# A change to a kernel

A Trainium2 kernel in raw Bass. Each change is traced through the code before it is run; then its result is given, and at the end why.

## The inputs

From the reference program:

~~~python
kernel_name = 'mk_gps_d1_gnn_r16_95bb1b'
~~~

The reference program's inputs, by name, type and shape:

~~~text
x: float32 [3125, 256]
src: int32 [100000]
dst: int32 [100000]
edge_attr_16: float32 [100000, 16]
L0_gnn_W_l: float32 [256, 256]
L0_gnn_b_l: float32 [256]
L0_gnn_W_r: float32 [256, 256]
L0_gnn_b_r: float32 [256]
L0_gnn_W_e: float32 [256, 16]
L0_gnn_att: float32 [4, 64]
L0_gnn_bias: float32 [256]
L0_mix_Wq: float32 [4, 256, 256]
L0_mix_Wk: float32 [4, 256, 256]
L0_mix_Wv: float32 [4, 256, 256]
L0_mix_Wo: float32 [4, 256, 256]
L0_mix_bo: float32 [4, 256]
L0_mix_ln1_g: float32 [4, 256]
L0_mix_ln1_b: float32 [4, 256]
L0_mix_W1: float32 [4, 256, 1024]
L0_mix_b1: float32 [4, 1024]
L0_mix_W2: float32 [4, 1024, 256]
L0_mix_b2: float32 [4, 256]
L0_mix_ln2_g: float32 [4, 256]
L0_mix_ln2_b: float32 [4, 256]
L0_ffn_Wr: float32 [256, 8]
L0_ffn_W1s: float32 [256, 1024]
L0_ffn_b1s: float32 [1024]
L0_ffn_W2s: float32 [1024, 256]
L0_ffn_b2s: float32 [256]
L0_ffn_W1p: float32 [8, 256, 1024]
L0_ffn_b1p: float32 [8, 1024]
L0_ffn_W2p: float32 [8, 1024, 256]
L0_ffn_b2p: float32 [8, 256]
~~~

## The kernel

This version passes the check below. Parts that the changes do not touch are left out, as marked.

~~~python
from contextlib import ExitStack
import numpy as np
import concourse.bass as bass
from concourse import mybir
F32 = mybir.dt.float32
I32 = mybir.dt.int32
U32 = mybir.dt.uint32
ALU = mybir.AluOpType
ACT = mybir.ActivationFunctionType
AX = mybir.AxisListType
N, D = 3125, 256
P = 125
NT = N // P
GT = 5
NG = NT // GT
# ... lines 16 to 21 left out
TE = 128
NTE = -(-E // TE)
NOWHERE = 1 << 20
WN = 112
NW = -(-N // WN)
GH = 4
HD = D // GH
GW = HD + 2
# ... lines 30 to 41 left out
ITEMS = 128 * CH
# ... lines 43 to 49 left out
WEIGH, SUM, ADD = 10, 11, 12
# ... lines 51 to 57 left out
EPS = 1e-5
# ... lines 59 to 74 left out
def layer_norm(v, s, tag, n, src, dst, st, mv, ve, rstd):
    v.sem_inc(s[tag + "_seen"], 1)
    for j in range(GT):
        v.bn_stats(st[:, j, :], src(j)).then_inc(s[tag + "_stats"], 1)
    v.wait_ge(s[tag + "_stats"], GT * n + GT)
    v.sem_inc(s[tag + "_seen"], 1)
    for j in range(GT):
        v.bn_aggr(mv[:, j, :], st[:, j, :]).then_inc(s[tag + "_aggr"], 1)
    v.wait_ge(s[tag + "_aggr"], GT * n + GT)
    v.tensor_scalar(ve[:, :], mv[:, :, 1], EPS, None, ALU.add).then_inc(s[tag + "_vareps"], 1)
    v.wait_ge(s[tag + "_rstd"], n + 1)
    for j in range(GT):
        v.tensor_scalar(dst(j), src(j), mv[:, j, 0:1], rstd[:, j:j + 1],
                        ALU.subtract, ALU.mult).then_inc(s[tag + "_out"], 1)
def rstd_side(p, s, tag, n, ve, rstd, mhalf):
    p.wait_ge(s[tag + "_vareps"], n + 1)
    p.tensor_tensor(rstd[:, :], ve[:, :], mhalf[:, :], ALU.pow).then_inc(s[tag + "_rstd"], 1)
def all_stats(v, s, tag, src, st, mv, ve, ready=None):
    for t in range(NT):
        if ready and t % GT == 0:
            ready(t // GT)
        v.bn_stats(st[:, t, :], src(t)).then_inc(s[tag + "_stats"], 1)
    v.wait_ge(s[tag + "_stats"], NT)
    for t in range(NT):
        v.bn_aggr(mv[:, t, :], st[:, t, :]).then_inc(s[tag + "_aggr"], 1)
    v.wait_ge(s[tag + "_aggr"], NT)
    v.tensor_scalar(ve[:, :], mv[:, :, 1], EPS, None, ALU.add).then_inc(s[tag + "_vareps"], 1)
    v.wait_ge(s[tag + "_rstd"], 1)
def normalised(v, s, tag, g, src, dst, mv, rstd):
    for t in range(g * GT, (g + 1) * GT):
        v.tensor_scalar(dst(t), src(t), mv[:, t, 0:1], rstd[:, t:t + 1], ALU.subtract, ALU.mult).then_inc(s[tag + "_out"], 1)
def row(x, g, j):
    return x[:, g * GT + j, :] if isinstance(g, int) else x[:, bass.ds(g * GT + j, 1), :].rearrange("p a d -> p (a d)")
def picked(a, l):
# ... lines 109 to 115 stand in the diff
        def ps(name, shape):
            return c.enter_context(nc.psum_tensor(name, shape, F32))
        KE = sb("m_ke", [P, NT, D])
        HT = sb("m_ht", [128, KC, N])
        H2 = sb("m_h2", [128, KC, GN])
        N2 = sb("m_n2", [P, GT, D])
        HID = sb("m_hid", [128, FC, GN])
        QE = sb("m_qe", [P, 2, GT, D])
        QH = HID[0:P, :, :].rearrange("p f n -> p (f n)")[:, 0:3 * GT * D].rearrange("p (g j d) -> p g j d", g=3, d=D)
        wqkv = sb("m_wqkv", [128, KC, 3 * D])
        wo = sb("m_wo", [128, KC, D])
        w1 = sb("m_w1", [128, KC, FF])
        w2 = sb("m_w2", [128, FC, D])
        ln2 = sb("m_ln2", [128, 2, KC])
        b1 = sb("m_b1", [128, FC])
        bias = sb("m_bias", [P, 2, D])
        ones = sb("m_ones", [128, 128])
        st = sb("m_st", [P, GT, 6])
        mv = sb("m_mv", [P, GT, 2])
# ... lines 135 to 144 stand in the diff
        qsum = sb("m_qsum", [P, NG, GT * MH])
        qrec = sb("m_qrec", [P, NG, GT * MH])
        KM = sb("m_kmax", [P, D])
        KG = sb("m_kgroup", [P, 2, D])
        KS = sb("m_ksum", [P, GT, D])
        KX = KS
        kcol = sb("m_kcol", [128, KC])
        kdiag = sb("m_kdiag", [128, KC, 128])
        KH = sb("m_kh", [128, KC, D])
        KB = sb("m_kb", [128, KC, D])
        CT = sb("m_ct", [128, KC, 128])
        rk = sb("m_rk", [128, KC])
        MO = sb("m_mo", [128, KC, D])
        pH = ps("m_pH", [128, 4, 512])
# ... lines 159 to 161 left out
        block = c.enter_context(nc.Block())
# ... lines 163 to 179 left out
        def _(sp):
            def load_ln1(l):
                sp.dma_start(ln1[:, 0, :], picked(w["ln1_g"], l)).then_inc(s["m_ln1_w"], 16)
                sp.dma_start(ln1[:, 1, :], picked(w["ln1_b"], l)).then_inc(s["m_ln1_w"], 16)
# ... lines 184 to 195 left out
            sp.sem_inc(s["m_ln1_w"], 32)
# ... lines 197 to 201 left out
                load_attn(l + 1)
                sp.wait_ge(s["m_o_out"], PER_O * l + PER_O + 2)
                load_ff(l + 1)
            sp.wait_ge(s["m_ksums"], DEPTH)
            sp.wait_ge(s["m_xx"], 16 * NG)
            for g in range(NG):
                tiles = slice(g * GT, (g + 1) * GT)
                sp.dma_start(KE[:, tiles, :], xx_d[:, tiles, :]).then_inc(s[f"m_whole{g}"], 16)
            for g in range(NG):
                sp.wait_ge(s[f"m_whole{g}"], 16)
        @block.gpsimd
        def _(p):
            p.memset(mhalf[:, :], -0.5).then_inc(s["m_const"], 1)
            p.memset(ones[:, :], 1.0).then_inc(s["m_const"], 1)
# ... lines 216 to 223 stand in the diff
                rows = slice(g * GN, (g + 1) * GN) if isinstance(g, int) else bass.ds(g * GN, GN)
                p.dma_start(parts[:, 0, :, :], group(x, g)).then_inc(s["m_parts"], 16)
                p.dma_start(parts[:, 1, :, :], group(xn_d, g)).then_inc(s["m_parts"], 16)
                p.dma_start(parts[:, 2, :, :], sums_d[rows, :].rearrange("(t p) d -> p t d", p=P)).then_inc(s["m_parts"], 16)
            def summed(g, n):
                p.wait_ge(s["m_parts"], 48 * n + 48)
                p.sem_inc(s["m_seen"], 1)
                p.tensor_tensor(parts[:, 0, :, :], parts[:, 0, :, :], parts[:, 1, :, :], ALU.add).then_inc(s["m_sum"], 1)
                p.wait_ge(s["m_sum"], 2 * n + 1)
                p.tensor_tensor(parts[:, 0, :, :], parts[:, 0, :, :], parts[:, 2, :, :], ALU.add).then_inc(s["m_sum"], 1)
                p.wait_ge(s["m_sum"], 2 * n + 2)
                p.sem_inc(s["m_seen"], 1)
                p.dma_start(group(xx_d, g), parts[:, 0, :, :]).then_inc(s["m_xx"], 16)
            parts_of(0)
            p.wait_ge(s["m_zero"], 1)
            p.dma_start(xg_d.rearrange("(c p) d -> p c d", p=128),
                        zero[:, :].unsqueeze(1).broadcast_to([128, xg_d.shape[0] // 128, D])).then_inc(s["m_zeroed"], 16)
            def rstd_of(n):
                rstd_side(p, s, "m_ln", n, ve, rstd, mhalf[:, 0:GT])
            def next_parts(g):
                p.wait_ge(s["m_xx"], 16 * g)
                p.sem_inc(s["m_seen"], 1)
# ... lines 246 to 280 left out
        def _(pe):
            def cols(g, j):
                return slice((g * GT + j) * P, (g * GT + j + 1) * P) if isinstance(g, int) else bass.ds((g * GT + j) * P, P)
            def transposes(n, src, ready, count, outs):
# ... lines 285 to 287 left out
                for k in range(KC):
                    for j in range(GT):
                        ins = pe.transpose(pT[:, GT * k + j, 0:P], src(j)[:, k * 128:(k + 1) * 128], ident[0:P, 0:P])
# ... lines 291 to 302 left out
            def context(l, g, first, last, q_turned):
                pe.wait_ge(s["m_kexp"], NG * l + g + 1)
                for j in range(GT):
                    f, e = first and j == 0, last and j == GT - 1
                    n_, k_ = row(KK, g, j), row(KE, g, j)
# ... lines 308 to 354 left out
            with pe.Fori(0, DEPTH) as l:
                def ln1_turned(g):
                    transposes(PER_T * l + FILL_LN1[g], lambda j: row(KK, g, j), "m_ln_out", 50 * l + LN1_DONE[g], PER_O * l)
                def q_turned(g):
                    transposes(PER_T * l + FILL_Q[g], lambda j: queries(g)[:, j, :], "m_qn", NG * l + g + 1, PER_O * l)
                def k_max_turned():
                    pe.wait_ge(s["m_kmax"], l + 1)
                    for k in range(KC):
                        ins = pe.transpose(pO0[:, k * 128:k * 128 + P], KM[:, k * 128:(k + 1) * 128], ident[0:P, 0:P])
# ... lines 364 to 408 left out
                    pe.wait_ge(s["m_o_out"], PER_O * l + m + 1)
                    pe.matmul(pO[m], CT[:, m, :], wo[:, m, :], start=True, stop=True).then_inc(s["m_o_full"], 1)
                pe.wait_ge(s["m_o_out"], PER_O * l + 4)
                attn_out(l, 0, OUT_FIRST, 0)
                attn_out(l, 1, OUT_ATTN(0), 1)
                transposes(T2(l, 0), lambda j: N2[:, j, :], "m_ln_out", 50 * l + 45, PER_O * l + OUT_ATTN(0) + GT)
                pe.wait_ge(s["m_ff_w"], 16 * FF_DMAS * l + 16 * FF_DMAS)
                for g in range(NG - 1):
                    if g:
                        attn_out(l, g + 1, OUT_ATTN(g), 1)
                    hidden(l, g)
                    transposes(T2(l, g + 1), lambda j: N2[:, j, :], "m_ln_out", 50 * l + 10 * g + 50, PER_O * l + OUT_ATTN(g) + GT)
                    mlp_out(l, g, OUT_MLP(g), 0)
                hidden(l, NG - 1)
# ... lines 423 to 428 stand in the diff
                        u = NT * n + g * GT + j
                        a.wait_ge(s["m_kq_full"], TILES * l + u + 1)
                        a.activation(queries(g)[:, j, :] if n else row(KE, g, j), pH[0:P, ROWS_OF(u), 0:D], ACT.Copy).then_inc(s["m_kq_act"], 1)
                def q_exp(g):
                    a.wait_ge(s["m_qless"], NG * l + g + 1)
                    a.activation(queries(g), queries(g), ACT.Exp, scale=QK_SCALE).then_inc(s["m_qexp"], 1)
                def k_exp(g):
                    a.wait_ge(s["m_ksub"], NG * l + g + 1)
                    kg = KE[:, g * GT:(g + 1) * GT, :]
                    a.activation(kg, kg, ACT.Exp, scale=QK_SCALE).then_inc(s["m_kexp"], 1)
                for g in range(NG):
                    rows_out(0, g, range(GT))
                rows_out(1, 0, range(GT))
                rows_out(1, 1, (0, 1, 2, 3))
# ... lines 443 to 471 left out
        def _(v):
            def norm(n, src, dst):
                layer_norm(v, s, "m_ln", n, src, dst, st, mv, ve, rstd)
# ... lines 475 to 486 left out
            def q_less(l, g):
# ... lines 488 to 490 left out
                v.tensor_tensor(by_heads(queries(g)), by_heads(queries(g)), qmax[:, :].unsqueeze(2).broadcast_to([P, GT * MH, MD]),
                                ALU.subtract).then_inc(s["m_qless"], 1)
# ... lines 493 to 513 left out
                v.wait_ge(s["m_qexp"], NG * l + g + 1)
                v.tensor_reduce(qsum[:, g, :], by_heads(queries(g)), AX.X, ALU.add).then_inc(s["m_qsum"], 1)
                v.wait_ge(s["m_qsum"], NG * l + g + 1)
                v.reciprocal(qrec[:, g, :], qsum[:, g, :]).then_inc(s["m_qrec"], 1)
            def add_rows(l, g, base, parity, which, n):
                x = XS[:, g * GT:(g + 1) * GT, :] if isinstance(g, int) else XS[:, bass.ds(g * GT, GT), :]
                v.tensor_tensor(x, x, bias[:, which, :].unsqueeze(1).broadcast_to([P, GT, D]), ALU.add).then_inc(s["m_biased"], 1)
                v.wait_ge(s["m_biased"], 2 * NG * l + n + 1)
                v.sem_inc(s["m_bias_seen"], 1)
                for j in range(GT):
                    v.wait_ge(s["m_o_full"], PER_O * l + base + j + 1)
                    x = row(XS, g, j)
                    v.tensor_tensor(x, x, pO[(j + parity) % 2][0:P, :], ALU.add).then_inc(s["m_o_out"], 1)
            def norm_after(l, g, n, base, dst):
                v.wait_ge(s["m_o_out"], PER_O * l + base + GT + 2)
# ... lines 529 to 554 stand in the diff
                    out_transposed(PER_T * l + FILL_LN1[g], group_cols(g), ln1)
                def q_out(g):
                    out_transposed(PER_T * l + FILL_Q[g], group_cols(g))
                def k_less(g):
                    if g == 0:
                        v.wait_ge(s["m_kmax_rows"], l + 1)
                        v.sem_inc(s["m_k_seen"], 1)
                    kg = KE[:, g * GT:(g + 1) * GT, :]
                    v.tensor_tensor(kg, kg, pO0[0:P, 256:512].unsqueeze(1).broadcast_to([P, GT, D]), ALU.subtract).then_inc(s["m_ksub"], 1)
                ln1_out(0)
                ln1_out(1)
                v.wait_ge(s["m_o_out"], PER_O * l + 2)
                norm(2 * NG * l, lambda j: row(XS, NG - 1, j), lambda j: row(KK, NG - 1, j))
                ln1_out(2)
                ln1_out(3)
# ... lines 570 to 579 left out
                for k in range(KC):
                    v.tensor_scalar(kdiag[:, k, :], ident[:, :], kcol[:, k:k + 1], None, ALU.mult).then_inc(s["m_kdiag"], 1)
# ... lines 582 to 602 left out
                for k in range(KC):
                    v.tensor_scalar(KB[:, k, :], pH[:, 2, 0:D], ln1[:, 1, k:k + 1], None, ALU.mult).then_inc(s["m_kb"], 1)
                v.wait_ge(s["m_moment"], l + 1)
                v.wait_ge(s["m_kb"], KC * l + KC)
                v.sem_inc(s["m_k_seen"], 1)
                for k in range(KC):
                    v.scalar_tensor_tensor(out=KH[:, k, :], in0=pH[:, k, 0:D], scalar=ln1[:, 0, k:k + 1], in1=KB[:, k, :],
# ... lines 610 to 626 left out
                def whole(g, base):
                    v.wait_ge(s["m_o_out"], PER_O * l + base + GT + 2)
                    v.wait_ge(s[f"m_whole{g}"], 16)
                    x, rest = XS[:, g * GT:(g + 1) * GT, :], KE[:, g * GT:(g + 1) * GT, :]
                    v.tensor_tensor(x, x, rest, ALU.add).then_inc(s["m_added"], 1)
                    v.wait_ge(s["m_added"], g + 1)
                def ln1_after(g):
                    if last:
                        whole(g, OUT_MLP(g))
                    norm_after(l, g, 10 * l + 2 * g + 3, OUT_MLP(g), lambda j: row(KK, g, j))
# ... lines 637 to 641 left out
                    out_transposed(T2(l, g + 1), to_h2, ln2)
                    add_rows(l, g, OUT_MLP(g), 0, 1, 2 * g + 2)
                ff_group(0, True)
                if last:
                    for g in range(1, NG - 1):
                        ff_group(g, False)
                else:
                    with v.Fori(1, NG - 1) as g:
                        ff_group(g, False)
                ln1_after(NG - 2)
                add_rows(l, NG - 1, OUT_LAST, 1, 1, 2 * NG - 1)
                if last:
                    whole(NG - 1, OUT_LAST)
                    norm(2 * NG * DEPTH, lambda j: row(XS, NG - 1, j), lambda j: row(KK, NG - 1, j))
# ... lines 656 to 662 stand in the diff
        def kept(name, shape, dt=F32):
            return keep.enter_context(nc.sbuf_tensor(name, shape, dt))
        XRW = kept("g_xr", [128, NW, GD])
        SRCX = kept("g_srcx", [TE, ITEMS], I32)
        DLX = kept("g_dlx", [TE, ITEMS])
        WP = kept("g_wp", [1, ITEMS // IG], I32)
        attx = kept("g_attx", [128, GD])
        we = kept("g_we", [ED, GD])
        bias = kept("g_bias", [WN, D])
        with ExitStack() as c:
            XL = c.enter_context(nc.sbuf_tensor("p_xl", [WN, NW, GD], F32))
            XT = c.enter_context(nc.sbuf_tensor("p_xt", [128, KC, NW * WN], F32))
            wlr = c.enter_context(nc.sbuf_tensor("p_wlr", [128, KC, 2, GD], F32))
            blr = c.enter_context(nc.sbuf_tensor("p_blr", [WN, 2, GD], F32))
            attb = c.enter_context(nc.sbuf_tensor("p_attb", [128, D], F32))
            st = c.enter_context(nc.sbuf_tensor("p_st", [P, NT, 6], F32))
            mv = c.enter_context(nc.sbuf_tensor("p_mv", [P, NT, 2], F32))
# ... lines 680 to 685 stand in the diff
                return c.enter_context(nc.sbuf_tensor(name, shape, dt))
            ends_i = sb("i_ends_i", [NW, 2, NTE], I32)
            below = sb("i_below", [NW, 2, NTE])
            wbase = sb("i_wbase", [NW, 2])
            counts = sb("i_counts", [NW, 2])
            nitems = sb("i_nitems", [NW, 1])
            evens = sb("i_evens", [NW, NTE // 2 + 1])
            wide = sb("i_wide", [NW, 2, 128])
            one28 = sb("i_one28", [NW, 128])
            upto = sb("i_upto", [NW, NW])
            inum = sb("i_inum", [128, CH])
            lane = sb("i_lane", [128, NW])
            tab = sb("i_tab", [128, 3, NW])
            shift = sb("i_shift", [128, NW])
# ... lines 700 to 724 left out
            pN = c.enter_context(nc.psum_tensor("i_pN", [128, 512], F32))
            pX = [pT[0:TE, 4 * n, :] for n in range(2)]
            block = c.enter_context(nc.Block())
            @block.sync
            def _(sp):
                def x_group(q):
                    sp.dma_start(XS[:, q * GT:(q + 1) * GT, :], x[:, q * GT:(q + 1) * GT, :]).then_inc(s[f"p_x{q}"], 16)
# ... lines 732 to 776 left out
            def _(a):
                def x_group(q):
                    a.dma_start(XS[:, q * GT:(q + 1) * GT, :], x[:, q * GT:(q + 1) * GT, :]).then_inc(s[f"p_x{q}"], 16)
# ... lines 780 to 785 left out
                for q in range(NG):
                    a.wait_ge(s["p_t_full"], q + 1)
                    for k in range(KC):
                        ins = a.activation(XT[:, k, q * GN:(q + 1) * GN].rearrange("p (j n) -> p j n", j=GT), pT[:, GT * k:GT * k + GT, 0:P], ACT.Copy)
                    ins.then_inc(s["p_t_out"], 1)
                    a.wait_ge(s["p_ln_out"], GT * q + GT)
                    a.dma_start(xn_d[:, q * GT:(q + 1) * GT, :], XS[:, q * GT:(q + 1) * GT, :]).then_inc(s["p_xn_d"], 16)
                    for w in range(READY[q], READY[q + 1]):
                        a.wait_ge(s["p_lr"], w + 1)
                        a.activation(XL[:, w, :], pP[0:WN, w % 4, 0:GD], ACT.Copy).then_inc(s["p_xl"], 1)
                a.wait_ge(s["i_ea"], 32)
                a.dma_start(eat_d[0:128, :], eaT[:, :]).then_inc(s["i_ea_out"], 16)
                a.dma_start(ea_d[0:128, :], ea[:, :]).then_inc(s["i_ea_out"], 16)
                for n in range(CH):
                    a.wait_ge(s["i_x"], CH + n + 1)
                    a.activation(DLX[:, n * 128:(n + 1) * 128], pX[(CH + n) % 2], ACT.Copy).then_inc(s["i_dl_out"], 1)
                a.wait_ge(s["i_ea_out"], 32)
                a.wait_ge(s["p_xn_d"], 16 * NG)
            @block.gpsimd
# ... lines 805 to 811 stand in the diff
                p.iota(lane[:, :], pattern=[[1, NW]], base=0, channel_multiplier=0, allow_small_or_imprecise_dtypes=True).then_inc(s["i_const"], 1)
                p.memset(edge[:, :], -1.0).then_inc(s["i_const"], 1)
                p.memset(one28[:, :], 1.0).then_inc(s["i_const"], 1)
                p.memset(beyond[:, :], NTE).then_inc(s["i_const"], 1)
                p.wait_ge(s["i_const"], 7)
                p.affine_select(out=upto[:, :], in_=one28[:, 0:NW], compare_op=ALU.is_ge, fill=0.0, base=0,
                                pattern=[[1, NW]], channel_multiplier=-1).then_inc(s["i_upto"], 1)
                def rstd_of(q):
                    p.wait_ge(s["p_ln_vareps"], q + 1)
                    p.tensor_tensor(rstd[:, q * GT:(q + 1) * GT], ve[:, q * GT:(q + 1) * GT], mhalf[:, 0:GT], ALU.pow).then_inc(s["p_ln_rstd"], 1)
                for q in range(3):
                    rstd_of(q)
                p.wait_ge(s["i_tile"], 1)
                for k in range(CH):
                    at = bass.IndirectOffsetOnAxis(ap=tile_i[:, k:k + 1], axis=0)
                    p.indirect_dma_start(out=src_i[:, k, :], out_offset=None, in_=g["src"], in_offset=at).then_inc(s["i_src" if k else "i_src0"], 16)
                    p.indirect_dma_start(out=dst_i[:, k, :], out_offset=None, in_=g["dst"], in_offset=at).then_inc(s["i_dst"], 16)
                    if k == 0:
# ... lines 830 to 835 stand in the diff
                p.wait_ge(s["i_x_out"], 1)
                p.wait_ge(s["p_t_full"], NG)
                p.wait_ge(s["p_xn_d"], 16 * NG)
                p.wait_ge(s["p_xl_d"], 16 * (NW // XW))
                for n in range(IG * EARLY):
                    p.indirect_dma_start(out=zone[:, n * GD:(n + 1) * GD], out_offset=None, in_=xl_d,
                                         in_offset=bass.IndirectOffsetOnAxis(ap=SRCX[:, n:n + 1], axis=0)).then_inc(s["g_early"], 16)
                p.wait_ge(s["g_early"], 16 * IG * EARLY)
            @block.tensor
            def _(pe):
                def window(n, w):
                    for k in range(KC):
                        ins = pe.matmul(pP[0:WN, w % 4, 0:GD], XT[:, k, w * WN:(w + 1) * WN], wlr[:, k, n, :], start=(k == 0), stop=(k == KC - 1))
                    ins.then_inc(s["p_lr"], 1)
                def index_turned(n):
# ... lines 851 to 855 left out
                    elif n == CH:
                        pe.wait_ge(s["i_dl"], 1)
                    if 2 <= n < CH + 2:
                        pe.wait_ge(s["i_x_out"], n - 1)
                    elif n >= CH + 2:
                        pe.wait_ge(s["i_dl_out"], n - CH - 1)
                    pe.transpose(pX[n % 2], (src_f if n < CH else dl)[:, n % CH, :], ident[:, :]).then_inc(s["i_x"], 1)
                for q in range(NG):
                    pe.wait_ge(s["p_ln_out"], GT * (q + 1))
                    if q:
                        pe.wait_ge(s["p_t_out"], q)
                    for k in range(KC):
                        for j in range(GT):
                            ins = pe.transpose(pT[:, GT * k + j, 0:P], XS[:, GT * q + j, k * 128:(k + 1) * 128], ident[0:P, 0:P])
                    ins.then_inc(s["p_t_full"], 1)
# ... lines 871 to 877 stand in the diff
                            pe.wait_ge(s["p_xl"], w - 3)
                        window(0, w)
                    if q == 0:
                        pe.wait_ge(s["i_wide"], 2)
                        pe.wait_ge(s["i_upto"], 1)
                        pe.matmul(pN[:, 0:NW], wide[:, 0, :], upto[:, :], start=True, stop=True)
                        pe.matmul(pN[:, NW:2 * NW], wide[:, 0, :], ident[0:NW, 0:NW], start=True, stop=True)
                        pe.matmul(pN[:, 2 * NW:3 * NW], wide[:, 1, :], ident[0:NW, 0:NW], start=True, stop=True).then_inc(s["i_tab"], 1)
                    elif q == 1:
                        pe.wait_ge(s["i_pair"], 2)
                        pe.transpose(pN[0:2 * CH, 128:256], pair[:, :, :].rearrange("p n c -> p (n c)"), ident[:, :]).then_inc(s["i_pair_turned"], 1)
                index_turned(0)
                for w in range(NW):
                    if w < 4:
# ... lines 892 to 897 left out
                    if w == ANY_TURN:
                        pe.wait_ge(s["i_any"], 2)
                        pe.transpose(pN[0:2 * CH, 0:128], anyb[:, :, :].rearrange("p n c -> p (n c)"), ident[:, :]).then_inc(s["i_any_turned"], 1)
            @block.vector
            def _(v):
# ... lines 903 to 914 left out
                def x_stats(q):
                    v.wait_ge(s[f"p_x{q}"], 16)
                    for t in range(q * GT, (q + 1) * GT):
                        v.bn_stats(st[:, t, :], XS[:, t, :]).then_inc(s["p_ln_stats"], 1)
                    v.wait_ge(s["p_ln_stats"], GT * q + GT)
                    for t in range(q * GT, (q + 1) * GT):
                        v.bn_aggr(mv[:, t, :], st[:, t, :]).then_inc(s["p_ln_aggr"], 1)
                    v.wait_ge(s["p_ln_aggr"], GT * q + GT)
                    v.tensor_scalar(ve[:, q * GT:(q + 1) * GT], mv[:, q * GT:(q + 1) * GT, 1], EPS, None, ALU.add).then_inc(s["p_ln_vareps"], 1)
                def x_norm(q):
                    v.wait_ge(s["p_ln_rstd"], q + 1)
                    normalised(v, s, "p_ln", q, lambda t: XS[:, t, :], lambda t: XS[:, t, :], mv, rstd)
# ... lines 927 to 937 left out
                then(v.tensor_tensor(nitems[:, :], counts[:, 0:1], counts[:, 1:2], ALU.subtract))
# ... lines 939 to 946 left out
                then(v.tensor_tensor(shift[:, :], tab[:, 2, :], tab[:, 0, :], ALU.subtract))
# ... lines 948 to 992 left out
                def between(w):
# ... lines 994 to 999 left out
                    elif w == 3:
                        v.wait_ge(s["i_next"], 1)
                        v.wait_ge(s["i_base"], 1)
                        v.tensor_tensor(dl[:, :, :], dst_f[:, :, :], base[:, :].unsqueeze(2).broadcast_to([128, CH, TE]), ALU.subtract).then_inc(s["i_dl"], 1)
# ... lines 1004 to 1033 left out
        with ExitStack() as mid:
            ACC = mid.enter_context(nc.sbuf_tensor("g_acc", [WN, NW, MW], F32))
            with ExitStack() as c:
                def sb(name, shape, dt=F32):
                    return c.enter_context(nc.sbuf_tensor(name, shape, dt))
# ... lines 1039 to 1056 left out
                OH = sb("b_oh", [TE, 2, IG, WN])
# ... lines 1058 to 1061 left out
                pS = c.enter_context(nc.psum_tensor("a_pS", [128, IG, 512], F32))
                pM = c.enter_context(nc.psum_tensor("b_pM", [128, 2, 512], F32))
                pA = c.enter_context(nc.psum_tensor("c_pA", [128, 512], F32))
                pY = c.enter_context(nc.psum_tensor("c_pY", [128, 512], F32))
                block = c.enter_context(nc.Block())
                TILES_AT, GATHER_AT, STORE_AT = 0, 2, 5
                def by_item(row):
                    return row.rearrange("p (h i) -> p h i", h=GH)
                def gathered(k):
                    if k < ZSLOTS:
                        return zone[:, k * IG * GD:(k + 1) * IG * GD].rearrange("p (i d) -> p i d", i=IG)
# ... lines 1073 to 1163 left out
                def _(p):
                    p.iota(node[:, :], pattern=[[0, 1]], base=0, channel_multiplier=1, allow_small_or_imprecise_dtypes=True).then_inc(s["a_const"], 1)
                    p.iota(nodes[:, :], pattern=[[1, WN]], base=0, channel_multiplier=0, allow_small_or_imprecise_dtypes=True).then_inc(s["a_const"], 1)
                    def slot(i, base, t):
                        if t == GATHER_AT:
                            p.wait_ge(s["s_tiles"], 16 * i + 16)
                            wait(p, "s_staged", 32 * i, 0)
                            p.sem_inc(s["a_seen"], 1)
# ... lines 1172 to 1174 left out
                        if t % BSTEPS == 0:
                            p.wait_ge(s[f"a_ix{t // BSTEPS}"], 16 * i + 16)
                            p.sem_inc(s["a_seen"], 1)
# ... lines 1178 to 1180 left out
                        p.sem_inc(s["a_seen"], 1)
                        for j in range(IG):
                            n = IG * (t % BSTEPS) + j
                            if j % 2 == 0:
                                wait(p, f"a_scored{j // 2}", base, t + 1 - AHEAD)
                                p.sem_inc(s["a_seen"], 1)
# ... lines 1187 to 1190 left out
                def _(pe):
                    def slot(i, base, t):
# ... lines 1193 to 1196 left out
                        def scores(h, ws):
                            wait(pe, f"a_gated{h}", base, t)
                            for j in (2 * h, 2 * h + 1):
                                o = pS[0:TE, j, 0:GD]
                                pe.matmul(o, lt[:, j, :], XRW[:, bass.ds(ws[h], 1), :].rearrange("p a d -> p (a d)"), start=True, stop=False)
                                ins = pe.matmul(o, ident[:, :], gathered(t)[:, j, :], start=False, stop=True)
# ... lines 1203 to 1218 left out
                        if tau == 0:
                            wait(pe, "a_alpha", base, t)
                            pe.transpose(pA[0:CP, 0:TE], AX_[:, par, :, :].rearrange("p h i -> p (h i)"), ident[:, :]).then_inc(s["c_turned"], 1)
                        elif tau == 3:
                            pe.wait_ge(s["c_p"], n)
                            pe.wait_ge(s["c_cl"], n)
                            for d in range(2):
                                ins = pe.transpose(pY[0:TE, 256 + d * CP:256 + (d + 1) * CP], PC[:, d, :], ident[0:CP, 0:CP])
# ... lines 1227 to 1242 left out
                        if tau == 0:
# ... lines 1244 to 1246 left out
                            eye = by_item(ident[0:CP, 0:CP])[:, :, 0:BI]
# ... lines 1248 to 1253 left out
                        if tau == 2:
                            pe.wait_ge(s["c_diff"], n)
                            pe.matmul(pA[0:1, 0:GH], FB[:, 0, 0:1], by_item(ident[0:CP, 0:CP])[:, :, 0], start=True, stop=True).then_inc(s["c_new"], 1)
                        elif tau == 4:
                            pe.wait_ge(s["c_fade"], n)
                            row = OH[0:1, (t - SUM) % 2, 0, :]
                            pe.matmul(pA[0:WN, 0:GH], row, fade[:, :], start=True, stop=False)
                            pe.matmul(pA[0:WN, 0:GH], row, minus[:, :], start=False, stop=True).then_inc(s["c_scale"], 1)
# ... lines 1262 to 1265 left out
                def _(a):
                    def slot(i, base, t):
                        tau, odd, n = chain_of(i, t)
                        par = 1 if odd else 0
                        if tau == 3:
                            a.wait_ge(s["c_back"], n)
                            a.activation(PCX[:, par, :, :, :].rearrange("p i h d -> p d h i"),
                                         pY[0:TE, 256:256 + 2 * CP].rearrange("p (d h i) -> p d h i", d=2, h=GH)[:, :, :, 0:BI], ACT.Copy).then_inc(s["c_pcx"], 1)
# ... lines 1274 to 1277 left out
                        if exists(base, t, -WEIGH):
# ... lines 1279 to 1282 left out
                            a.activation(m[:, :, 0:GD].rearrange("p i (h d) -> p i h d", h=GH)[:, :, :, HD:GW], of[:, first:first + IG, :, :], ACT.Copy)
                            for j in range(IG if exists(base, t, 0) else IG // 2):
                                for h in range(GH):
                                    part = slice(h * GW, h * GW + HD)
                                    ins = a.activation(m[:, j, part], gathered(ts)[:, j, part], ACT.Copy, scale=of[:, first + j, h, 0:1])
# ... lines 1288 to 1294 left out
                def _(v):
# ... lines 1296 to 1311 left out
                    def slot(i, base, t):
# ... lines 1313 to 1359 left out
                        elif tau == 2:
                            v.wait_ge(s["c_max"], n)
                            v.tensor_tensor(FB[:, 1, :], scores, FB[:, 0, :], ALU.subtract).then_inc(s["c_diff"], 1)
                        elif tau == 3:
                            v.wait_ge(s["c_new"], n)
                            v.tensor_tensor(fade[:, :], by_item(ST[0:1, 1 - par, 0, 0:CP])[:, :, BI], pA[0:1, 0:GH], ALU.subtract).then_inc(s["c_step"], 1)
# ... lines 1366 to 1379 left out
                        if tau == 1:
# ... lines 1381 to 1383 left out
                            v.sem_inc(s["c_seen"], 1)
# ... lines 1385 to 1409 left out
            with ExitStack() as c:
                def sb(name, shape, dt=F32):
                    return c.enter_context(nc.sbuf_tensor(name, shape, dt))
# ... lines 1413 to 1424 left out
                pL = c.enter_context(nc.psum_tensor("e_pL", [128, 2, 512], F32))
                pE = c.enter_context(nc.psum_tensor("e_pE", [128, 6, 512], F32))
# ... lines 1427 to 1430 left out
                block = c.enter_context(nc.Block())
# ... lines 1432 to 1435 left out
                def _(sp):
# ... lines 1437 to 1439 left out
                    for k, v1 in enumerate(ln1_of):
                        sp.dma_start(ln1[:, k, :], v1).then_inc(s["e_ln1"], 16)
                    for q in range(NG):
                        sp.dma_start(XS[:, q * GT:(q + 1) * GT, :], xn_d[:, q * GT:(q + 1) * GT, :]).then_inc(s["e_xs"], 16)
                    for n in range(4):
                        at = slice(n * QUARTER, (n + 1) * QUARTER)
                        sp.wait_ge(s["e_silu"], n + 1)
                        sp.dma_start(sums_d.rearrange("(w p) d -> p w d", p=WN)[:, at, :], S[:, at, :]).then_inc(s["e_stored"], 16)
# ... lines 1448 to 1451 left out
                def _(pe):
                    def turned(n):
                        if n >= 2:
                            pe.wait_ge(s["e_laT"], n - 1)
                        for i in range(LW):
                            ins = pe.transpose(pL[:, n % 2, i * WN:(i + 1) * WN], la[:, LW * n + i, :], ident[0:WN, 0:WN])
                        ins.then_inc(s["e_lt"], 1)
                    def sums(n):
# ... lines 1460 to 1463 left out
                        for i in range(EW):
# ... lines 1465 to 1467 left out
                            ins = pe.matmul(o, ident[0:WN, 0:WN], XL[:, w, :], start=False, stop=True)
# ... lines 1469 to 1478 left out
                def _(a):
                    a.activation(la[:, :, 0:WN], ident[0:WN, 0:WN].unsqueeze(1).broadcast_to([WN, NW, WN]), ACT.Copy).then_inc(s["e_eye"], 1)
                    for n in range(NW // LW):
                        a.wait_ge(s["e_lt"], n + 1)
                        a.activation(laT[:, n * LW * WN:(n + 1) * LW * WN], pL[:, n % 2, 0:LW * WN], ACT.Copy).then_inc(s["e_laT"], 1)
                    for n in range(2):
# ... lines 1485 to 1488 left out
                        for w in range(n * HALF, (n + 1) * HALF):
                            for h in range(GH):
                                part = slice(h * GW, h * GW + HD)
                                ins = a.activation(EO[:, w, part], XL[:, w, part], ACT.Copy, scale=e12[:, 1, w, h:h + 1])
# ... lines 1493 to 1499 left out
                def _(v):
# ... lines 1501 to 1519 left out
                    def gates(n):
# ... lines 1521 to 1523 left out
                        v.tensor_tensor(e12[:, 0, at, :], cmax[:, at, :], m[:, at, :], ALU.subtract)
                        v.tensor_tensor(e12[:, 1, at, :], own[:, at, :], m[:, at, :], ALU.subtract).then_inc(s["e_less"], 1)
# ... lines 1526 to 1559 left out
HB = BS // 2
HALF_BLOCKS = (2 * N + EXPERTS * (HB - 1)) // HB
# ... lines 1562 to 1568 left out
def experts(nc, s, XS, NR, ident, w, out, xg_d, y_d):
    with ExitStack() as c:
        def sb(name, shape, dt=F32):
            return c.enter_context(nc.sbuf_tensor(name, shape, dt))
        def ps(name, shape):
            return c.enter_context(nc.psum_tensor(name, shape, F32))
# ... lines 1575 to 1606 left out
        before = room[:, :].rearrange("p (b e) -> p b e", e=EXPERTS)
# ... lines 1608 to 1628 left out
        block = c.enter_context(nc.Block())
# ... lines 1630 to 1646 left out
        def _(sp):
# ... lines 1648 to 1650 left out
            def free(G):
                sp.wait_ge(s["f_gelu"], FC * G - FC + 4)
                sp.sem_inc(s["f_seen"], 1)
            def load_b2(b, h):
                e = sp.value_load(table[0:1, 0, (slice(b, b + 1) if isinstance(b, int) else bass.ds(b, 1))], min_val=0, max_val=EXPERTS - 1)
                sp.wait_ge(s["f_drained"], 2 * (FIRST + b))
                sp.sem_inc(s["f_seen"], 1)
# ... lines 1658 to 1680 left out
            for g in range(NG):
                sp.wait_ge(s["f_done"], 2 * GT * (g + 1))
                sp.dma_start(rows[:, g * GT:(g + 1) * GT, :], XS[:, g * GT:(g + 1) * GT, :]).then_inc(s["f_stored"], 16)
            sp.wait_ge(s["f_stored"], 16 * NG)
        @block.gpsimd
        def _(p):
# ... lines 1687 to 1702 left out
            for t in range(NT):
                for k in range(2):
                    p.indirect_dma_start(out=xg_d, out_offset=bass.IndirectOffsetOnAxis(ap=posi[:, k, t:t + 1], axis=0),
# ... lines 1706 to 1715 left out
            def fetch(b, h):
                p.wait_ge(s["f_xgt"], b + 1)
                p.dma_start(tiles(XG, b, h), at(xg_d, b)).then_inc(s[f"f_xg{h}"], 16)
# ... lines 1719 to 1739 left out
        def _(pe):
# ... lines 1741 to 1748 left out
            for g in range(NG):
                if g:
                    pe.wait_ge(s["f_t_out"], g)
                for k in range(KC):
                    for j in range(GT):
                        ins = pe.transpose(pL[:, GT * k + j, 0:P], NR[:, GT * g + j, k * 128:(k + 1) * 128], ident[0:P, 0:P])
# ... lines 1755 to 1791 left out
            def turn(b, h):
                pe.wait_ge(s["f_xgt"], b + 1)
                pe.wait_ge(s[f"f_xg{h}"], (8 * b + 16) if h == 0 else (8 * b + 8))
                for k in range(KC):
                    for r in range(1 if single(b) else 2):
                        ins = pe.transpose(pT[:, h, (2 * k + r) * 128:(2 * k + r + 1) * 128],
                                           XG[:, h, r, k * 128:(k + 1) * 128], ident[:, :])
# ... lines 1799 to 1853 left out
        def _(v):
# ... lines 1855 to 1859 left out
            v.sem_inc(s["f_gelu"], 4)
            v.sem_inc(s["f_drained"], 2)
            v.sem_inc(s["f_xgt"], 2)
# ... lines 1863 to 1874 left out
            v.tensor_tensor(rw[:, :, :], logits, spread(rmax[:, :]), ALU.subtract).then_inc(s["f_lsub"], 1)
# ... lines 1876 to 1906 left out
            v.tensor_tensor(rank[:, :, :], upto[:, :, :], tot[:, :, :], ALU.subtract)
            v.tensor_scalar(limit[:, :], nb[:, 1, :], float(BS), None, ALU.mult)
            v.tensor_tensor(odd[:, :], nb[:, 0, :], nb[:, 1, :], ALU.subtract)
# ... lines 1910 to 1912 left out
            v.tensor_tensor(base[:, :], nbi[:, :], nb[:, 1, :], ALU.subtract)
# ... lines 1914 to 1916 left out
            then(v.tensor_tensor(jump[:, :], oddi[:, :], odd[:, :], ALU.subtract))
# ... lines 1918 to 1922 left out
            then(v.tensor_tensor(jump[:, :], jump[:, :], limit[:, :], ALU.subtract))
# ... lines 1924 to 1932 left out
            v.tensor_scalar(left[:, :], jnum[:, :], spill[:, 0:1], None, ALU.subtract)
# ... lines 1934 to 1938 left out
            then(v.tensor_tensor(eo[:, :], eo[:, :], eb[:, 0, PAIRS:BLOCKS], ALU.subtract))
# ... lines 1940 to 1945 left out
            then(v.tensor_tensor(XS[:, :, :], XS[:, :, :], b2s[:, :].unsqueeze(1).broadcast_to([P, NT, D]), ALU.add))
# ... lines 1947 to 1954 left out
            def unit_rows(u):
                G = unit_step(u)
                for j, t in enumerate(tiles_of(u)):
                    v.wait_ge(s["f_rows"], 2 * G + j + 1)
                    v.tensor_tensor(XS[:, t, :], XS[:, t, :], pO[0:P, j, 0:D], ALU.add).then_inc(s["f_drained"], 1)
# ... lines 1960 to 1984 left out
            def combine(g):
                v.wait_ge(s[f"f_mine{g}"], 32 * GT)
                for k, rows in enumerate((NR, Y1)):
                    for t in range(g * GT, (g + 1) * GT):
                        v.scalar_tensor_tensor(out=XS[:, t, :], in0=rows[:, t, :], scalar=gate[:, k, t:t + 1], in1=XS[:, t, :],
# ... lines 1990 to 1998 left out
def gps_layer(nc, a, out):
    with ExitStack() as c:
        zone = c.enter_context(nc.sbuf_tensor("XS", [128, NT * D], F32))
        XS = zone[0:P, :].rearrange("p (t d) -> p t d", d=D)
        ident = c.enter_context(nc.sbuf_tensor("ident", [128, 128], F32))
        dram = lambda n, shape, dt=F32: nc.dram_tensor(n, shape, dt).ap()
        xn_d, xx_d = dram("xn_d", (P, NT, D)), dram("xx_d", (P, NT, D))
        sums_d = dram("sums_d", (NW * WN, D))
        scratch = {"key": dram("key_d", (ITEMS * TE + 2,)), "dl": dram("dl_d", (ITEMS, TE)),
                   "eat": dram("eat_d", (STAGED, ED * TE)), "ea": dram("ea_d", (STAGED, ED * TE)), "tl": dram("tl_d", (STAGED,), I32),
                   "xl": dram("xl_d", (NW * WN, GD)), "wl": dram("wl_d", (ITEMS,), I32),
                   "breaks": dram("breaks_d", (ITEMS, 2 * TE)), "any": dram("any_d", (2, ITEMS))}
        xg_d, y_d = dram("xg_d", (HALF_BLOCKS * HB, D)), dram("y_d", (HALF_BLOCKS * HB, D))
        s = Names(nc)
        with nc.Block() as block:
            @block.gpsimd
            def _(p):
                p.memset(ident[:, :], 0.0).then_inc(s["const"], 1)
                p.wait_ge(s["const"], 1)
                p.affine_select(out=ident[:, :], in_=ident[:, :], compare_op=ALU.not_equal, fill=1.0, base=0,
                                pattern=[[-1, 128]], channel_multiplier=1).then_inc(s["const"], 1)
                p.wait_ge(s["const"], 2)
        part = lambda prefix: {n[len(prefix):]: v for n, v in a.items() if n.startswith(prefix)}
# ... lines 2022 to 2032 stand in the diff
        s.give_back()
def laid_out(inputs):
    a = {n: np.asarray(v) for n, v in inputs.items()}
    tiles = NTE + 1
    spare = tiles * TE - E
    ea = np.pad(a["edge_attr_16"], ((0, spare), (0, 0))).reshape(tiles, TE, ED)
    src = np.pad(a["src"], (0, spare)).reshape(tiles, TE)
    dst = np.pad(a["dst"], (0, spare), constant_values=NOWHERE).reshape(tiles, TE)
    d = {"x": a["x"].reshape(NT, P, D).transpose(1, 0, 2), "gnn_src": src, "gnn_dst": dst, "gnn_dstT": dst.T, "gnn_ea": ea.reshape(tiles, -1),
         "gnn_eaT": ea.transpose(0, 2, 1).reshape(tiles, -1)}
    d["gnn_W_eT"] = a["L0_gnn_W_e"].T
    for n in ("att", "bias"):
        d[f"gnn_{n}"] = a[f"L0_gnn_{n}"]
    def wide(v):
# ... lines 2047 to 2053 left out
    for n in ("Wq", "Wk", "Wv", "Wo", "bo", "W1", "W2", "b2"):
        d[f"mix_{n}"] = a[f"L0_mix_{n}"]
    for n in ("ln1_g", "ln1_b", "b1", "ln2_g", "ln2_b"):
        d[f"mix_{n}"] = columns(a[f"L0_mix_{n}"])
# ... lines 2058 to 2073 left out
~~~

## The check

Each version is built for the chip and then run in the instruction-level simulator with its race detector on. The run must end, and the outputs must be finite and agree with the reference within bounds. A version can fail by a data race, a semaphore race, a deadlock, NaN or inf, wrong values, a read of memory that it has not written, or a refusal by the build. The simulator fills memory that was never written with NaN and refuses most reads of bytes that still belong to an earlier tile.

## Change 1, to the kernel above

~~~diff
--- before.py
+++ after.py
@@ -109,7 +109,7 @@
     if isinstance(l, int):
         return a[l]
     return a[bass.ds(l, 1)].rearrange("a b c -> (a b) c" if len(a.shape) == 3 else "a b -> (a b)")
-def mixer(nc, s, XS, KK, ident, w, xg_d, x, xn_d, sums_d, xx_d, ln1):
+def mixer(nc, s, XS, KK, ident, w, xg_d, x, xn_d, sums_d, xx_d, ln1, scale0):
     with ExitStack() as c:
         def sb(name, shape, dt=F32):
             return c.enter_context(nc.sbuf_tensor(name, shape, dt))
@@ -135,10 +135,6 @@
         ve = sb("m_ve", [P, GT])
         rstd = sb("m_rstd", [P, GT])
         mhalf = sb("m_mhalf", [P, NT])
-        st0 = sb("m_st0", [P, NG - 1, GT, 6])
-        mv0 = sb("m_mv0", [P, NG - 1, GT, 2])
-        ve0 = sb("m_ve0", [P, NG - 1, GT])
-        rstd0 = sb("m_rstd0", [P, NG - 1, GT])
         zero = sb("m_zero", [128, D])
         parts = sb("m_parts", [P, 3, GT, D])
         qmax = sb("m_qmax", [P, GT * MH])
@@ -216,8 +212,6 @@
             p.memset(CT[:, :, :], 0.0).then_inc(s["m_const"], 1)
             p.memset(zero[:, :], 0.0).then_inc(s["m_zero"], 1)
             p.wait_ge(s["m_const"], 3)
-            for g in range(NG - 1):
-                rstd_side(p, s, "m_ln0", g, ve0[:, g, :], rstd0[:, g, :], mhalf[:, 0:GT])
             def group(a, g):
                 return a[:, g * GT:(g + 1) * GT, :] if isinstance(g, int) else a[:, bass.ds(g * GT, GT), :]
             def parts_of(g):
@@ -423,6 +417,8 @@
                 mlp_out(l, NG - 1, OUT_LAST, 1)
         @block.scalar
         def _(a):
+            for t in range(2 * GT, 4 * GT):
+                a.activation(KK[:, t, :], XS[:, t, :], ACT.Copy, scale=scale0[:, t:t + 1]).then_inc(s["m_first_out"], 1)
             with a.Fori(0, DEPTH) as l:
                 def rows_out(n, g, tiles):
                     for j in tiles:
@@ -529,26 +525,17 @@
                 norm(n, lambda j: row(XS, g, j), dst)
             for name, k in (("m_t_out", 1), ("m_o_out", 2), ("m_gelu", 2)):
                 v.sem_inc(s[name], k)
-            def first_stats(g):
-                for j in range(GT):
-                    v.bn_stats(st0[:, g, j, :], XS[:, g * GT + j, :]).then_inc(s["m_ln0_stats"], 1)
-                v.wait_ge(s["m_ln0_stats"], GT * g + GT)
-                for j in range(GT):
-                    v.bn_aggr(mv0[:, g, j, :], st0[:, g, j, :]).then_inc(s["m_ln0_aggr"], 1)
-                v.wait_ge(s["m_ln0_aggr"], GT * g + GT)
-                v.tensor_scalar(ve0[:, g, :], mv0[:, g, :, 1], EPS, None, ALU.add).then_inc(s["m_ln0_vareps"], 1)
-            def first_norm(g):
-                v.wait_ge(s["m_ln0_rstd"], g + 1)
+            for g in range(2):
                 if g:
                     v.sem_inc(s["m_ln_out"], GT)
                 for j in range(GT):
-                    v.tensor_scalar(row(KK, g, j), XS[:, g * GT + j, :], mv0[:, g, j, 0:1], rstd0[:, g, j:j + 1],
-                                    ALU.subtract, ALU.mult).then_inc(s["m_ln_out"], 1)
-            first_stats(0)
-            for g in range(1, NG - 1):
-                first_stats(g)
-                first_norm(g - 1)
-            first_norm(NG - 2)
+                    t = g * GT + j
+                    v.tensor_scalar(KK[:, t, :], XS[:, t, :], scale0[:, t:t + 1], None, ALU.mult).then_inc(s["m_ln_out"], 1)
+            v.wait_ge(s["m_ln_out"], 3 * GT)
+            v.wait_ge(s["m_first_out"], GT)
+            v.sem_inc(s["m_ln_out"], 2 * GT)
+            v.wait_ge(s["m_first_out"], 2 * GT)
+            v.sem_inc(s["m_ln_out"], 2 * GT)
             def layer(l, last):
                 v.wait_ge(s["m_ln1_w"], 32 * l + 32)
                 def ln1_out(g):
@@ -656,7 +643,7 @@
             with v.Fori(0, DEPTH - 1) as l:
                 layer(l, False)
             layer(DEPTH - 1, True)
-def graph_attention(nc, s, zone, XS, ident, x, xn_d, g, sums_d, scratch, ln1, ln1_of):
+def graph_attention(nc, s, zone, XS, ident, x, xn_d, g, sums_d, scratch, ln1, ln1_of, scale0):
     key_d, dl_d, eat_d, ea_d, xl_d, wl_d, tl_d, breaks_d, any_d = (scratch[n] for n in ("key", "dl", "eat", "ea", "xl", "wl", "tl", "breaks", "any"))
     by_head = lambda a: a.rearrange("p (h d) -> p h d", h=GH)
     with ExitStack() as keep:
@@ -680,6 +667,7 @@
             ve = c.enter_context(nc.sbuf_tensor("p_ve", [P, NT], F32))
             rstd = c.enter_context(nc.sbuf_tensor("p_rstd", [P, NT], F32))
             mhalf = c.enter_context(nc.sbuf_tensor("p_mhalf", [P, NT], F32))
+            eps0 = c.enter_context(nc.sbuf_tensor("p_eps0", [P, NT], F32))
             pT = c.enter_context(nc.psum_tensor("p_pT", [128, 12, 128], F32))
             pP = c.enter_context(nc.psum_tensor("p_pP", [128, 4, 512], F32))
             def sb(name, shape, dt=F32):
@@ -805,7 +793,8 @@
             def _(p):
                 p.memset(mhalf[:, :], -0.5).then_inc(s["p_const"], 1)
                 p.memset(XT[:, :, N:], 0.0).then_inc(s["p_const"], 1)
-                p.wait_ge(s["p_const"], 2)
+                p.memset(eps0[:, :], EPS).then_inc(s["p_const"], 1)
+                p.wait_ge(s["p_const"], 3)
                 p.iota(wbase[:, :], pattern=[[WN, 2]], base=0, channel_multiplier=WN, allow_small_or_imprecise_dtypes=True).then_inc(s["i_const"], 1)
                 p.iota(evens[:, :], pattern=[[2, NTE // 2 + 1]], base=0, channel_multiplier=0, allow_small_or_imprecise_dtypes=True).then_inc(s["i_const"], 1)
                 p.iota(inum[:, :], pattern=[[128, CH]], base=0, channel_multiplier=1, allow_small_or_imprecise_dtypes=True).then_inc(s["i_const"], 1)
@@ -830,6 +819,14 @@
                         rstd_of(3)
                     elif k == 2:
                         rstd_of(4)
+                for n in range(2):
+                    if n:
+                        p.wait_ge(s["p_scale0"], n)
+                    p.tensor_tensor(scale0[:, :], scale0[:, :] if n else mv[:, :, 1], rstd[:, :], ALU.mult).then_inc(s["p_scale0"], 1)
+                p.wait_ge(s["p_scale0"], 2)
+                p.tensor_tensor(scale0[:, :], scale0[:, :], eps0[:, :], ALU.add).then_inc(s["p_scale0"], 1)
+                p.wait_ge(s["p_scale0"], 3)
+                p.tensor_tensor(scale0[:, :], scale0[:, :], mhalf[:, :], ALU.pow).then_inc(s["p_scale0"], 1)
                 at = bass.IndirectOffsetOnAxis(ap=tile_i[:, 0:1], axis=0)
                 p.indirect_dma_start(out=eaT[:, :], out_offset=None, in_=g["eaT"], in_offset=at).then_inc(s["i_ea"], 16)
                 p.indirect_dma_start(out=ea[:, :], out_offset=None, in_=g["ea"], in_offset=at).then_inc(s["i_ea"], 16)
@@ -871,7 +868,7 @@
                     if q == 0:
                         pe.wait_ge(s["p_linear"], 1)
                     elif q == NG - 1:
-                        pe.wait_ge(s["p_const"], 2)
+                        pe.wait_ge(s["p_const"], 3)
                     pe.wait_ge(s["p_t_out"], q + 1)
                     for w in range(READY[q], READY[q + 1]):
                         if w >= 4:
@@ -2022,11 +2019,12 @@
         s.give_back()
         s = Names(nc)
         ln1 = c.enter_context(nc.sbuf_tensor("m_ln1", [128, 2, KC], F32))
-        graph_attention(nc, s, zone, XS, ident, a["x"], xn_d, part("gnn_"), sums_d, scratch, ln1, (a["mix_ln1_g"][0], a["mix_ln1_b"][0]))
+        scale0 = c.enter_context(nc.sbuf_tensor("m_scale0", [P, NT], F32))
+        graph_attention(nc, s, zone, XS, ident, a["x"], xn_d, part("gnn_"), sums_d, scratch, ln1, (a["mix_ln1_g"][0], a["mix_ln1_b"][0]), scale0)
         s.give_back()
         normed = c.enter_context(nc.sbuf_tensor("normed", [P, NT, D], F32))
         s = Names(nc)
-        mixer(nc, s, XS, normed, ident, part("mix_"), xg_d, a["x"], xn_d, sums_d, xx_d, ln1)
+        mixer(nc, s, XS, normed, ident, part("mix_"), xg_d, a["x"], xn_d, sums_d, xx_d, ln1, scale0)
         s.give_back()
         s = Names(nc)
         experts(nc, s, XS, normed, ident, part("ffn_"), out, xg_d, y_d)
~~~

### Trace

1. The diff, hunk by hunk.
 - `mixer` gains a `scale0` parameter; `st0`, `mv0`, `ve0`, `rstd0` go.
 - The Pool loop of `rstd_side(... "m_ln0" ...)` goes.
 - ScalarE, before its `Fori`: ten `a.activation(KK[:, t, :], XS[:, t, :], ACT.Copy, scale=scale0[:, t:t + 1])` for tiles 10 to 19, each adding 1 to `m_first_out`.
 - VectorE: `first_stats`/`first_norm` go; ten `tensor_scalar` multiplies for groups 0 and 1 come in, plus waits and `sem_inc`s on `m_ln_out`.
 - `graph_attention` gains `scale0` and `eps0` `[P, NT]`; `p_const` rises from 2 to 3 on Pool and PE.
 - Pool, after the `CH` loop: four `tensor_tensor`s building `scale0`, counted in `p_scale0`.
 - `gps_layer` allocates `m_scale0` and passes it on.

2. Arithmetic. `XS` is normalised in place by `normalised(...)`, stored to `xn_d`, and reloaded by `sp.dma_start(XS..., xn_d...)` under `e_xs`. So in `mixer`, `XS` holds rows of mean 0 and variance var·rstd². The Pool chain gives var·rstd, then var·rstd², then +EPS, then the power -0.5. That is the rstd of a second layer norm, and the mean is zero up to rounding. The values are right if every operand is read complete.

3. Space. `m_scale0` and `eps0` are 25 fp32 each, 100 bytes per partition. The mixer loses 480+160+80+80 = 800 bytes. Growth is small, and operands are fp32 SBUF tensors, legal on Pool; `scale0[:, t:t + 1]` is a `[P, 1]` pointer operand, legal on ScalarE and VectorE.

4. `p_const`. Three increments now: `mhalf`, the `XT` tail, `eps0`. Both printed waits ask for 3, so `eps0` is complete before the Pool chain, and PE's `XT` wait still covers the tail.

5. Pool chain, operand `mv`. Does Pool read `mv[:, :, 1]` before VectorE wrote it? `x_stats(q)` waits on `p_ln_aggr` at GT*q+GT before issuing the `ve` add that raises `p_ln_vareps`. `rstd_of(4)` waits `p_ln_vareps` ≥ 5. All 25 `bn_aggr`s are then done. Closed.

6. Pool chain, operand `rstd`. The first instruction (n = 0) multiplies `mv[:, :, 1]` by `rstd[:, :]`, all 25 columns. Columns 15 to 19 come from `rstd_of(3)` at k = 0, columns 20 to 24 from `rstd_of(4)` at k = 2. Both are Pool `tensor_tensor`s that raise `p_ln_rstd` on completion. Which line holds the new read until those writes land? `if n: p.wait_ge(s["p_scale0"], n)` is skipped at n = 0. Between `rstd_of(4)` and the read stand only the indirect DMA starts of later k, if any, with no wait. `p.wait_ge(s["p_ln_vareps"], 5)` precedes the write of columns 20 to 24, so it cannot order it. The waits `i_x_out`, `p_t_full` and `p_xn_d`, which would follow from VectorE having seen `p_ln_rstd`, come after the chain. Before the change only VectorE read `rstd`, behind `v.wait_ge(s["p_ln_rstd"], q + 1)`.

7. Does Pool's own order close it? The Trainium skill's GPSIMD Engine Reference states that completion gates only whatever waits on the instruction's semaphore and does not hold back the next Pool instruction; its stale-read case is for partitions another core wrote. Here each core reads its own 16 partitions, so silicon may well deliver fresh data. The programming model, though, asks for same-engine waits. The kernel observes this for same-partition Pool dependences: `p.wait_ge(s["const"], 1)` between the `ident` memset and the `affine_select`, `p.wait_ge(s["m_sum"], 2 * n + 1)` between the two adds, and the new `p_scale0` waits inside this very chain. The read of `rstd` has no such edge, on any schedule. For columns 20 to 24 it stays open: write and read of the same SBUF bytes with no ordering.

8. Rest of the chain. n = 1 waits 1, the add waits 2, the pow waits 3; each in-place step is covered. The pow's result is read only in `mixer`, a later block.

9. ScalarE in `mixer`. Groups 2 and 3 write `KK` tiles 10 to 19. VectorE waits `m_first_out` ≥ 5 before `sem_inc` 10, and ≥ 10 before the next 10. ScalarE's queue is strict FIFO, so 5 means tiles 10 to 14. PE learns of it through `m_ln_out`. `add_rows` later writes `XS` only after VectorE passed `m_first_out` 10. Closed.

10. `m_ln_out` counts. Later waits of `50 * l + 45` and `50 * l + 10 * g + 50`, with the norms between, put the layer-one groups at 5, 15, 25, 35, 40. New totals: g = 0 gives 5; g = 1 adds 5 by `sem_inc` and 5 by completions, 15; then 25 and 35. The totals agree.

11. `m_ln_out`, order of the increments. For g = 1 the code runs `v.sem_inc(s["m_ln_out"], GT)` directly after issuing group 0's five multiplies. Can 5 be met before they finish? The skill's PSUM page says a sequencer's semaphore op waits only for earlier instructions to be dispatched. The `sem_inc` alone can therefore bring the value to 5, and PE's `ln1_turned(0)`, waiting for 5, may transpose `KK` tiles 0 to 4 while VectorE still writes them. Formerly the group 1 `sem_inc` came after `first_stats(2)`, whose wait on `m_ln0_aggr` stood behind group 0's writes in VectorE's queue; that wait left with the block. The old group 3 `sem_inc` also followed group 2's writes closely, yet PE's turn of group 2 sits behind `m_t_out` from VectorE's later `ln1_out` work. Nothing comparable precedes `ln1_turned(0)`, since `m_t_out` is pre-raised by 1. A second fault stays open, of semaphore kind and, in memory, also an unordered `KK` access.

12. Weighing. The `rstd` read comes first in the run, in the graph block, and lacks an ordering edge on every schedule. The `m_ln_out` early crossing comes later and depends on dispatch running ahead. The forecast is a data race on `p_rstd` between Pool's `rstd_of(4)` and the first `scale0` product; the semaphore fault in the mixer is second. The residual doubt is whether Pool's own order is accepted for same-core partitions.

Verdict before the run: it fails with a data race (chance of passing: 9 in 100).

### Result

The version failed with a data race.

~~~text
RaceCondition: Single-core race (core 0)
READ(p_rstd) without proper synchronization with prior op WRITE(p_rstd) which is Pool instruction #30, but this READ is only synchronized with Pool instructions through #25.
Prior Instruction I-284 :  PL TensorTensor wait:S[p_ln_vareps]>=5 out=[dt.float32@p_rstd_set+20:[[25, 125], [1, 5]]] in=[dt.float32@p_ve_set+20:[[25, 125], [1, 5]], dt.float32@p_mhalf_set:[[25, 125], [1, 5]]] op=AluOpType.pow  update:S[p_ln_rstd]++1
Current Instruction I-309 :  PL TensorTensor out=[dt.float32@m_scale0_set:[[25, 125], [1, 25]]] in=[dt.float32@p_mv_set+1:[[50, 125], [2, 25]], dt.float32@p_rstd_set:[[25, 125], [1, 25]]] op=AluOpType.mult  update:S[p_scale0]++1
~~~

## Trying a fix

Step 6 found this: I-309 reads all 25 `p_rstd` columns, Pool #30 (I-284) writes columns 20 to 24, and the read is synchronized only through #25. Pool must wait for `p_ln_rstd` at `NG`. Step 11's early `sem_inc` likewise needs a wait for group 0's writes.

~~~diff
--- before.py
+++ after.py
@@ -528,4 +528,5 @@
             for g in range(2):
                 if g:
+                    v.wait_ge(s["m_ln_out"], GT)
                     v.sem_inc(s["m_ln_out"], GT)
                 for j in range(GT):
@@ -820,4 +821,5 @@
                     elif k == 2:
                         rstd_of(4)
+                p.wait_ge(s["p_ln_rstd"], NG)
                 for n in range(2):
                     if n:
~~~

`rstd_of` raises `p_ln_rstd` once per group, so the wait for `NG` = 5 covers every column and Pool has already issued all five writes. In the mixer, group 0's five completions satisfy the new wait for 5 before `sem_inc` adds 5; totals stay 5, 15, 25, 35. Neither wait can starve. No space is added. The remaining risk is a later fault hidden by the first, in the handover of `scale0` or in left-out mixer lines. Chance of passing: 85 in 100.

The patched version passed the check.

The pass confirms that the two waits together meet the check; the patched version was not run on a chip. The `p_ln_rstd` wait cures the reported race by completing every column before the read. The `m_ln_out` hunk was not tested alone, so the run does not prove that it was needed. Pool gives up issuing the product behind the last power, and VectorE issuing group 1 behind group 0. The first wait could also stand right after `rstd_of(4)`.

## Why change 1 failed

The rule comes from the message and from the kernel's own habit: an earlier place in Pool's queue is not completion, so a read of written bytes needs a wait that the write's completion leads to, or an explicit drain. `summed` keeps it with `p.wait_ge(s["m_sum"], 2 * n + 1)`. Before the change, VectorE alone read `rstd` in this block, behind its own wait.

Harm on a chip is not settled. Both operands start at partition 0, so each Q7 core would read the partitions it wrote. The Trainium skill's GPSIMD Engine Reference describes stale reads across different cores, and says that completion does not hold back the next Pool instruction.

The trace in hindsight. Step 6 decided it, naming the pair that the message prints. The result settles the doubt left in steps 7 and 12: same-core order on Pool does not satisfy the checker.

Step 10's thresholds rest on `LN1_DONE`, which is left out, as does "waiting for 5" in step 11. Step 11's remark on group 2 and `m_t_out` rests on left-out lines of `transposes`.

The second fault, the `sem_inc` of group 1 directly after group 0's multiplies, was never shown by a run. The patched version does not have it: `v.wait_ge(s["m_ln_out"], GT)` now holds that `sem_inc` until the five writes complete.

To carry over. When a Pool instruction is added that reads what an earlier Pool instruction wrote, look for a wait between them that can pass only after the write has completed, or an explicit drain. A wait that precedes the write does not count. When a block is removed, check whether its waits had kept a later bare `sem_inc` behind earlier writes.
